# A change to a kernel

A Trainium2 kernel in raw Bass. Each change is traced through the code before it is run; then its result is given, and at the end why.

## The inputs

From the reference program:

~~~python
kernel_name = 'mk_sandwich_d1_jaxref_r4_9dda8c'
~~~

The reference program's inputs, by name, type and shape:

~~~text
L0_attn_x: float32 [1, 4096, 256]
L0_attn_ln1_g: float32 [256]
L0_attn_ln1_b: float32 [256]
L0_attn_ln2_g: float32 [256]
L0_attn_ln2_b: float32 [256]
L0_attn_att_mix_k: float32 [1, 1, 256]
L0_attn_att_mix_v: float32 [1, 1, 256]
L0_attn_att_mix_r: float32 [1, 1, 256]
L0_attn_time_decay: float32 [256]
L0_attn_time_first: float32 [256]
L0_attn_Wk: float32 [256, 256]
L0_attn_Wv: float32 [256, 256]
L0_attn_Wr: float32 [256, 256]
L0_attn_Wo: float32 [256, 256]
L0_attn_ffn_mix_k: float32 [1, 1, 256]
L0_attn_ffn_mix_r: float32 [1, 1, 256]
L0_attn_Wk_ffn: float32 [1024, 256]
L0_attn_Wr_ffn: float32 [256, 256]
L0_attn_Wv_ffn: float32 [256, 1024]
L0_ffn_w1s: float32 [256, 1024]
L0_ffn_w2s: float32 [256, 1024]
L0_ffn_w3s: float32 [1024, 256]
L0_ffn_W1: float32 [8, 256, 1024]
L0_ffn_W2: float32 [8, 256, 1024]
L0_ffn_W3: float32 [8, 1024, 256]
L0_ffn_Wg: float32 [256, 8]
~~~

## The kernel

This version passes the check below. Parts that the changes do not touch are left out, as marked.

~~~python
from contextlib import ExitStack
import concourse.bass as bass
from concourse import mybir
F32 = mybir.dt.float32
F16 = mybir.dt.float16
I32 = mybir.dt.int32
U32 = mybir.dt.uint32
ALU = mybir.AluOpType
ACT = mybir.ActivationFunctionType
AX = mybir.AxisListType
P = 128
T = 4096
C = 256
CT = C // P
F = 1024
FT = F // P
E = 8
CH = 256
TT = CH // P
# ... lines 20 to 27 stand in the diff
KS = 64.0
HS = 64.0
PIECE = CT * F
BIG = -1e38
GUS = 4
def wait(eng, sem, value):
    if not isinstance(value, int) or value > 0:
        eng.wait_ge(sem, value)
def build(nc, a):
    ctx = ExitStack()
    with ctx:
        def sb(name, shape, dt=F32):
            return ctx.enter_context(nc.sbuf_tensor(name, [P] + list(shape), dt))
# ... lines 41 to 43 left out
        def S(name):
            if name not in sems:
                sems[name] = ctx.enter_context(nc.semaphore(name))
            return sems[name]
        w_split = nc.dram_tensor("w_split", (E, P, 3, 2, PIECE), F16).ap()
        routed_rows = nc.dram_tensor("routed_rows", (E * REGION, ROW), F32).ap()
        small = {n: sb("w_" + n, [2, CT, C], F16) for n in ("k", "v", "r", "o", "fr")}
        w_fk = sb("w_fk", [2, CT, F], F16)
        w_fv = sb("w_fv", [2, FT, C], F16)
# ... lines 53 to 57 left out
        expert_w = [arena[:, b * 6 * PIECE:(b + 1) * 6 * PIECE].rearrange("p (m h n) -> p m h n", m=3, h=2)
# ... lines 59 to 62 left out
        rec_vec = sb("rec_vec", [3, CT])
        neg_decay = sb("neg_decay", [CT, CH])
        neg_half = sb("neg_half", [TT])
        eps = sb("eps", [TT])
        iota_e = sb("iota_e", [E])
        iota_s = sb("iota_s", [NS, E])
# ... lines 69 to 75 stand in the diff
        x_res = sb("x_res", tok)
        xa = [sb(f"xa{b}", tok) for b in range(2)]
        normed = sb("normed", tok)
        normed2 = sb("normed2", tok)
        xnT = [sb(f"xnT{b}", [CT, CH + 1]) for b in range(2)]
        xn2T = [sb(f"xn2T{b}", [CT, CH + 1]) for b in range(2)]
# ... lines 82 to 88 left out
        er = sb("er", chan)
        top = sb("top", [CT, CH + 1])
        aa = sb("aa", [CT, CH + 1])
        bb = sb("bb", [CT, CH + 1])
        dist = sb("dist", chan)
        den, now = mixed[0:2]
        ex = sb("ex", [4, CT, CH])
        rw_s = sb("rw_s", [2] + chan, F16)
# ... lines 97 to 102 stand in the diff
        rows = [sb(f"rows{b}", [TT, ROW]) for b in range(2)]
        xf_s = sb("xf_s", [2] + chan, F16)
        gu = [sb(f"gu{b}", [CH]) for b in range(GUS)]
# ... lines 106 to 108 left out
        logit = sb("logit", [TT, E])
        best = sb("best", [TT, 8])
        best_at = sb("best_at", [TT, 8], U32)
        best_f = sb("best_f", [TT])
        onehot = sb("onehot", [TT, E], F16)
        next_row = sb("next_row", [TT, E])
# ... lines 115 to 122 stand in the diff
        ones_row = sb("ones_row", [E])
        slot_f = sb("slot_f", [3, NS])
        behind, skipped = (b.rearrange("p k n -> p (k n)")[:, 0:NS * E].rearrange("p (s e) -> p s e", e=E)
# ... lines 126 to 129 left out
        slot_rest = [rows[b][:, 1, SHARED:] for b in range(2)]
        slot_xs = [mix_s[b][:, :, :, 0:P] for b in range(2)]
        slot_g = [ex[:, b].rearrange("p k n -> p (k n)") for b in range(2)]
        slot_h = [kf_s[:, :, :, b * P:(b + 1) * P] for b in range(2)]
# ... lines 134 to 136 left out
        tp = [ps(f"tp{b}", [CT, CH]) for b in range(2)]
        up = [ps(f"up{b}", [2, CH]) for b in range(4)]
        yp = [ps(f"yp{b}", tok) for b in range(2)]
        x_tok = a["x"].rearrange("o (c t p) d -> (o c) p t d", c=NC, p=P)
# ... lines 141 to 145 left out
        pieces = [(tiles(a[n]), CT, C, flat(small[w]))
# ... lines 147 to 161 left out
        def own_pieces(when, i, part=0):
# ... lines 163 to 169 left out
        def on(c):
            return not isinstance(c, int) or 0 <= c < NC
        def at_step(i, n):
            return isinstance(i, int) and i == n
        def chunk_steps(eng, step):
            turns = (NC - 4) // 2 - 1
            for i in range(-1, 4):
                step(i, i % 2, i // 2)
            with eng.Fori(0, turns) as turn:
                step(2 * turn + 4, 0, turn + 2)
                step(2 * turn + 5, 1, turn + 2)
            for i in range(4 + 2 * turns, NC + 2):
                step(i, i % 2, i // 2)
# ... lines 183 to 191 left out
        def is_slot(j):
            return not isinstance(j, int) or 0 <= j < NS
        block = ctx.enter_context(nc.Block())
        E_NOW, E_KEEP, E_OLD, E_DECAY = range(4)
        @block.sync
        def _(sp):
            def load_own(n):
                src, k, width, _ = pieces[n]
# ... lines 200 to 202 left out
                sp.dma_start(own_raw[b][:, 0:k * width].rearrange("p (k n) -> p k n", k=k),
                             src).then_inc(S(f"piece_in{b}"), 16)
            def load_expert(e, m):
                src = tiles(a[("W1", "W2", "W3")[m]][bass.ds(e, 1)].rearrange("e k n -> (e k) n"))
# ... lines 207 to 209 left out
                sp.dma_start(raw[m].rearrange("p (k n) -> p k n", k=(CT, CT, FT)[m]),
                             src).then_inc(S(f"piece_in{m}"), 16)
            def store_expert(e, m):
                wait(sp, S(f"expert_lo{m}"), e + 1)
                sp.dma_start(w_split[bass.ds(e, 1), :, m], cut[m % 2]).then_inc(S(f"expert_out{m}"), 16)
# ... lines 215 to 217 left out
            def zeros_behind_tokens():
                sp.wait_ge(S("zero_at"), 1)
                sp.wait_ge(S("zero_row"), 1)
                n = CH // P + 1
# ... lines 222 to 228 stand in the diff
                if on(i - 1):
                    wait(sp, S("x1"), i - 1)
                    sp.dma_start(x_res[:], x_tok[bass.ds(i - 1, 1)]).then_inc(S("x_res"), 16)
                if on(i + 2):
                    wait(sp, S("normed"), TT * (i + 2))
                    sp.dma_start(x_in[:], x_tok[bass.ds(i + 2, 1)]).then_inc(S("x_in"), 16)
# ... lines 235 to 238 left out
                if at_step(i, NC):
                    zeros_behind_tokens()
            chunk_steps(sp, step)
            sp.wait_ge(S("zeroed"), 16 * E)
        def three(pe, out, stat, mov, first, last):
            pe.matmul(out, stat(0), mov(0), start=first, stop=False)
            pe.matmul(out, stat(0), mov(1), start=False, stop=False)
            return pe.matmul(out, stat(1), mov(0), start=False, stop=last)
        @block.tensor
        def _(pe):
            def transposes(bank, src, done):
                for t in range(TT):
                    for k in range(CT):
                        m = pe.transpose(bank[:, k, t * P:(t + 1) * P], src[:, t, k * P:(k + 1) * P], ident[:])
                m.then_inc(S(done), 1)
            def channel_major(bank, weights, x, done):
# ... lines 255 to 258 left out
                m.then_inc(S(done), 1)
            def token_major(bank, x, w, tiles, done):
# ... lines 261 to 264 left out
                m.then_inc(S(done), 1)
            pe.wait_ge(S("ident"), 2)
            pe.wait_ge(S("triangle"), 3)
            def step(i, p, h):
# ... lines 269 to 274 left out
                def shared_up(f):
                    if f > 3:
                        if on(c1):
                            wait(pe, S("relu"), 4 * c1 + f - 3)
                        else:
                            wait(pe, S("gu"), FT * c2 + f - 3)
                    elif f and on(c0):
                        wait(pe, S(("key", "val", "er")[f - 1]), c0 + 1)
# ... lines 283 to 285 left out
                def channel_mix_up(q):
                    if on(c2):
                        wait(pe, S("gu"), FT * c2 + q + 1)
# ... lines 289 to 310 left out
                if on(c1):
                    wait(pe, S("normed2"), TT * (c1 + 1))
                    wait(pe, S("xnT"), CT * (c0 + 1) if on(c0) else CT * NC)
                    transposes(tp[1], normed2, "t2_mm")
                if on(c2):
                    wait(pe, S("xf"), TT * (c2 + 1))
# ... lines 317 to 351 left out
                if on(c1):
                    wait(pe, S("kf_lo"), 4 * (c1 + 1))
                    wait(pe, S("y_sh"), c1 - 1)
                    token_major(yp[1], kf_s, lambda s, k: w_fv[:, s, k, :], FT, "fv_mm")
                if on(c0):
                    if at_step(i, 0):
# ... lines 358 to 361 left out
                if on(c2):
                    if at_step(i, 2):
                        pe.wait_ge(S("piece_lo"), N_OWN)
                    wait(pe, S("sh_lo"), FT * (c2 + 1))
                    wait(pe, S("x3a"), c1 + 1 if on(c1) else NC)
                    token_major(yp[1], sh_s, lambda s, k: shared_w[:, 2, s, k * C:(k + 1) * C], FT, "sh_dn_mm")
            chunk_steps(pe, step)
            def slot_step(j, b, h):
                if is_slot(j + 1):
                    wait(pe, S(f"slot_x_in{1 - b}"), 16 * (h + b + 1))
                    wait(pe, S("slot_x_lo"), j)
                    for k in range(CT):
# ... lines 374 to 382 stand in the diff
                                f = q * FT // 2 + g
                                for k in range(CT):
                                    mm = three(pe, up[2 * q + m][:].rearrange("p k n -> p (k n)")[:, g * P:(g + 1) * P],
                                               lambda s: expert_w[b][:, m, s, k * F + f * P:k * F + (f + 1) * P],
# ... lines 387 to 393 stand in the diff
                        mm = three(pe, yp[1 - b][:, 0, :], lambda s: slot_h[1 - b][:, s, f, :],
                                   lambda s: expert_w[1 - b][:, 2, s, f * C:(f + 1) * C], f == 0, f == FT - 1)
                    mm.then_inc(S("slot_dn"), 1)
            pe.wait_ge(S("placed"), NC)
            pe.wait_ge(S("y_sh"), NC)
            slot_steps(pe, slot_step)
        @block.scalar
        def _(act):
            act.dma_start(rec_vec[:, 0, :], a["v_decay"]).then_inc(S("vec_in"), 16)
            act.dma_start(rec_vec[:, 2, :], a["v_first"]).then_inc(S("vec_in"), 16)
# ... lines 404 to 406 left out
            act.activation(rec_vec[:, 1, :], rec_vec[:, 0, :], ACT.Exp).then_inc(S("decay"), 1)
            def own_hi(n):
                _, k, width, dst = pieces[n]
                b = OWN_BUFFER[n]
                act.wait_ge(S(f"piece_in{b}"), 16 * own_in_raw(b, n + 1))
                act.activation(dst[:, 0, :], own_raw[b][:, 0:k * width], ACT.Copy,
                               scale=WS).then_inc(S("piece_hi"), 1)
            def expert_hi(e, m):
# ... lines 415 to 419 left out
                elif m == 1:
# ... lines 421 to 428 left out
            def channel_norm(dst, bank, g, b, c, mm, done, mixes, n_mix, halo):
                wait(act, S(mm), c + 1)
                wait(act, S(mixes), n_mix * CT * (c - 1))
                wait(act, S(halo), c)
# ... lines 433 to 438 stand in the diff
            def step(i, p, h):
                c0, c1, c2 = i, i - 1, i - 2
                def sh_hi(f):
                    wait(act, S("gu"), FT * c2 + f + 1)
                    wait(act, S("sh_dn_mm"), c2)
                    act.activation(sh_s[:, 0, f, :], gu[f % GUS][:], ACT.Copy).then_inc(S("sh_hi"), 1)
                def gelu(f):
                    wait(act, S("sh_up_mm"), FT * c2 + f + 1)
                    wait(act, S("sh_lo"), FT * c2 + f + 1 - GUS)
                    act.activation(gu[f % GUS][:], up[(3 + f) % 4][:, 0, :], ACT.Gelu,
                                   scale=1 / WS).then_inc(S("gelu"), 1)
                def kf(q):
                    n = 4 * c1 + q
                    r = relu_k[q % 2]
                    wait(act, S("fk_mm"), n + 1)
                    wait(act, S("kf_lo"), n - 1)
                    act.activation(r[:], up[(11 + q) % 4][:], ACT.Relu, scale=KS ** 0.5 / WS).then_inc(S("relu"), 1)
                    wait(act, S("relu"), n + 1)
                    act.activation(r[:], r[:], ACT.Square).then_inc(S("kf"), 1)
# ... lines 458 to 469 stand in the diff
                    wait(act, S("rw_lo"), c0)
                    wait(act, S("k_mm"), c0 + 1)
# ... lines 472 to 474 left out
                if on(c1):
                    channel_norm(xn2T[1 - p], tp[1], G2, B2, c1, "t2_mm", "xn2T", "mix2", 2, "halo2")
                if on(c2):
                    wait(act, S("t4_mm"), c2 + 1)
                    wait(act, S("sh_up_mm"), FT * c2)
                    act.activation(xf_s[:, 0], tp[0][:], ACT.Copy).then_inc(S("xf_hi"), 1)
                if on(c0):
                    wait(act, S("r_mm"), c0 + 1)
                    act.activation(er[:], up[2][:], ACT.Exp, scale=-1 / WS).then_inc(S("er"), 1)
                    wait(act, S("dist"), c0 + 1)
                    for n, v in ((E_OLD, 2), (E_DECAY, 1)):
                        for k in range(CT):
                            act.activation(ex[:, n, k, :], dist[:, k, :], ACT.Relu,
                                           bias=rec_vec[:, v, k:k + 1]).then_inc(S("above"), 1)
                    wait(act, S("below0"), 4 * (c0 + 1))
                    act.activation(ex[:, 0:2], ex[:, 0:2], ACT.Exp).then_inc(S("exps"), 1)
# ... lines 491 to 494 left out
                if on(c0):
                    wait(act, S("above"), 4 * (c0 + 1))
                    act.activation(ex[:, 2:4], ex[:, 2:4], ACT.Exp, scale=-1.0).then_inc(S("exps"), 1)
# ... lines 498 to 506 stand in the diff
                if on(c0):
                    wait(act, S("rw"), c0 + 1)
# ... lines 509 to 515 stand in the diff
                    act.activation(gate_r[:], yp[0][:], ACT.Tanh, scale=0.5 / WS).then_inc(S("sig"), 1)
                if on(i + 1):
                    for m in range(3):
                        wait(act, S("mix"), CT * (3 * (i + 1) + m + 1))
                        wait(act, S(("k", "v", "r")[m] + "_mm"), i + 1)
                        act.activation(mix_s[m][:, 0], mixed[m][:], ACT.Copy).then_inc(S("mix_hi"), 1)
                for n in own_pieces(OWN_HI, i, 2):
# ... lines 523 to 528 stand in the diff
                    act.activation(rows[p][:, :, SHARED:SHARED + C], yp[1][:], ACT.Copy,
                                   scale=1 / (WS * HS)).then_inc(S("y_sh"), 1)
            def mix2_hi(c1):
                wait(act, S("fk_mm"), 4 * c1)
# ... lines 533 to 571 stand in the diff
                                       scale=1 / WS).then_inc(S("slot_gelu"), 1)
                        wait(act, S("slot_g"), 2 * j + q + 1)
                        wait(act, S("slot_dn"), j - 1)
# ... lines 575 to 585 stand in the diff
            def held(sem, value):
                wait(dve, sem, value)
                if not isinstance(value, int):
                    dve.memset(hold_dve[:], 0.0)
            dve.memset(neg_half[:], -0.5).then_inc(S("const"), 1)
            dve.memset(eps[:], EPS).then_inc(S("const"), 1)
            def own_lo(n):
                _, k, width, dst = pieces[n]
                dve.wait_ge(S("piece_hi"), n + 1)
                dve.scalar_tensor_tensor(out=dst[:, 1, :], in0=own_raw[OWN_BUFFER[n]][:, 0:k * width],
                                         scalar=WS, in1=dst[:, 0, :], op0=ALU.mult,
                                         op1=ALU.subtract).then_inc(S("piece_lo"), 1)
            def expert_lo(e, m):
                wait(dve, S("expert_hi"), 3 * e + m + 1)
                dve.scalar_tensor_tensor(out=cut[m % 2][:, 1, :], in0=raw[m], scalar=WS, in1=cut[m % 2][:, 0, :],
                                         op0=ALU.mult, op1=ALU.subtract).then_inc(S(f"expert_lo{m}"), 1)
            def moments(n, src, c):
                for t in range(TT):
                    dve.bn_stats(stats[n][:, t, :], src[:, t, :]).then_inc(S(f"stats{n}"), 1)
                held(S(f"stats{n}"), TT * (c + 1))
                for t in range(TT):
                    dve.bn_aggr(mv[n][:, t, :], stats[n][:, t, :]).then_inc(S(f"mv{n}"), 1)
            def normalized(dst, src, n, factor, done):
                for t in range(TT):
                    dve.tensor_scalar(dst[:, t, :], src[:, t, :], mv[n][:, t, 0:1], inv[n][:, factor, t:t + 1],
                                      ALU.subtract, ALU.mult).then_inc(S(done), 1)
# ... lines 612 to 619 left out
            def halo(buf, c, b, done, norm):
                wait(dve, S(norm), CT * (c + 1))
                last = 0 if isinstance(c, int) and c == 0 else CH
                dve.tensor_copy(buf[b][:, :, 0:1], buf[1 - b][:, :, last:last + 1]).then_inc(S(done), 1)
            def mix0(c, b):
                x = xnT[b]
                wait(dve, S("delta"), c + 1)
                for m in range(3):
                    for k in range(CT):
                        dve.scalar_tensor_tensor(out=mixed[m][:, k, :], in0=delta[:, k, :],
                                                 scalar=vec[:, MK + m, k:k + 1], in1=x[:, k, 0:CH],
                                                 op0=ALU.mult, op1=ALU.add).then_inc(S("mix"), 1)
            def mix2(c, b):
                x = xn2T[b]
                wait(dve, S("delta2"), c + 1)
                wait(dve, S("kf_lo"), 4 * c)
                for m in (1, 0):
                    for k in range(CT):
                        dve.scalar_tensor_tensor(out=mixed2[m][:, k, :], in0=delta2[:, k, :],
                                                 scalar=vec[:, FK + m, k:k + 1], in1=x[:, k, 0:CH],
                                                 op0=ALU.mult, op1=ALU.add).then_inc(S("mix2"), 1)
            def mix2_lo(c):
                for m in (1, 0):
                    wait(dve, S("mix2_hi"), 2 * c + 2 - m)
                    dve.tensor_tensor(mix2_s[m][:, 1], mixed2[m][:], mix2_s[m][:, 0],
                                      ALU.subtract).then_inc(S("mix2_lo"), 1)
            def carry_and_top(c):
                for st in (top, aa, bb):
                    dve.tensor_copy(st[:, :, 0:1], st[:, :, CH:CH + 1]).then_inc(S("carry"), 1)
                wait(dve, S("key"), c + 1)
                wait(dve, S("carry"), 3 * (c + 1))
                for k in range(CT):
                    dve.tensor_tensor_scan(out=top[:, k, 1:CH + 1], data0=neg_decay[:, k, :], data1=key[:, k, :],
                                           initial=top[:, k, 0:1], op0=ALU.add, op1=ALU.max).then_inc(S("top"), 1)
            def distances(c):
                wait(dve, S("top"), CT * (c + 1))
                dve.tensor_tensor(dist[:], key[:], top[:, :, 0:CH], ALU.subtract).then_inc(S("dist"), 1)
            def held_below_zero(c):
                wait(dve, S("dist"), c + 1)
                for n, v in ((E_NOW, 2), (E_KEEP, 1)):
                    for k in range(CT):
                        dve.tensor_scalar(ex[:, n, k, :], dist[:, k, :], rec_vec[:, v, k:k + 1], 0.0,
                                          ALU.add, ALU.min).then_inc(S("below0"), 1)
            def recurrence_b(c):
                wait(dve, S("exps"), 2 * (c + 1))
                wait(dve, S("val"), c + 1)
                dve.tensor_tensor(dist[:], ex[:, E_KEEP], val[:], ALU.mult).then_inc(S("kept"), 1)
                for k in range(CT):
                    dve.tensor_tensor_scan(out=bb[:, k, 1:CH + 1], data0=ex[:, E_DECAY, k, :],
                                           data1=ex[:, E_KEEP, k, :], initial=bb[:, k, 0:1], op0=ALU.mult,
                                           op1=ALU.add).then_inc(S("bb"), 1)
            def recurrence_a(c):
                wait(dve, S("kept"), c + 1)
                for k in range(CT):
                    dve.tensor_tensor_scan(out=aa[:, k, 1:CH + 1], data0=ex[:, E_DECAY, k, :],
                                           data1=dist[:, k, :], initial=aa[:, k, 0:1], op0=ALU.mult,
# ... lines 676 to 697 stand in the diff
                wait(dve, S("rw_hi"), c + 1)
                dve.tensor_tensor(rw_s[:, 1], val[:], rw_s[:, 0], ALU.subtract).then_inc(S("rw_lo"), 1)
            def x2_moments(c, b):
                wait(dve, S("wo_mm"), c + 1)
                dve.scalar_tensor_tensor(out=x2[:], in0=yp[0][:], scalar=1 / WS, in1=xa[b][:], op0=ALU.mult,
                                         op1=ALU.add).then_inc(S("x2"), 1)
                wait(dve, S("x2"), c + 1)
                moments(1, x2, c)
            def ln2(c):
                wait(dve, S("inv1"), c + 1)
                wait(dve, S("t2_mm"), c)
                normalized(normed2, x2, 1, 1, "normed2")
            def x3_moments(c):
                wait(dve, S("sig"), c + 1)
                wait(dve, S("fv_mm"), c + 1)
                dve.scalar_tensor_tensor(out=gate_r[:], in0=gate_r[:], scalar=1.0, in1=yp[1][:],
                                         op0=ALU.add, op1=ALU.mult).then_inc(S("x3a"), 1)
                wait(dve, S("x3a"), c + 1)
                dve.scalar_tensor_tensor(out=gate_r[:], in0=gate_r[:], scalar=0.5 / (WS * KS), in1=x2[:],
                                         op0=ALU.mult, op1=ALU.add).then_inc(S("x3"), 1)
                wait(dve, S("x3"), c + 1)
                moments(2, gate_r, c)
            def x1_moments(c, b, h):
# ... lines 721 to 724 left out
                wait(dve, S(f"scattered{b}"), 16 * TT * h)
                x1 = rows[b][:, :, X1:X1 + C]
                dve.tensor_tensor(x1, gate_r[:], x_res[:], ALU.add).then_inc(S("x1"), 1)
                wait(dve, S("x1"), c + 1)
                moments(3, x1, c)
                if not isinstance(c, int) or c >= 2:
                    dve.tensor_scalar(rows[b][:, :, ID:ID + 1], rows[b][:, :, ID:ID + 1], float(2 * CH), None,
                                      ALU.add).then_inc(S("ids"), 1)
            def xf(c, b):
# ... lines 734 to 750 stand in the diff
            def placing(c, b, h):
                flat_rank = tp[0][:, 1, 0:TT * E].rearrange("p (t e) -> p t e", t=TT)
                total = tp[0][:, 1, TT * E:2 * TT * E].rearrange("p (t e) -> p t e", t=TT)
                wait(dve, S("rank_mm"), c + 1)
                wait(dve, S("next_row"), c)
                dve.tensor_tensor(place[:], flat_rank, next_row[:], ALU.add).then_inc(S("place"), 1)
                dve.tensor_tensor(next_row[:], total, next_row[:], ALU.add).then_inc(S("next_row"), 1)
                wait(dve, S("place"), 2 * c + 1)
                dve.tensor_tensor(place[:], place[:], onehot[:], ALU.mult).then_inc(S("place"), 1)
                wait(dve, S("place"), 2 * c + 2)
                dve.tensor_reduce(row_f[:], place[:], AX.X, ALU.add).then_inc(S("row_f"), 1)
                wait(dve, S("row_f"), c + 1)
                wait(dve, S(f"scattered{b}"), 16 * TT * h)
                dve.tensor_copy(row_of[b][:], row_f[:]).then_inc(S("placed"), 1)
# ... lines 765 to 767 left out
            dve.memset(bb[:], 0.0).then_inc(S("state0"), 1)
# ... lines 769 to 772 left out
            dve.wait_ge(S("decay"), 1)
            dve.wait_ge(S("state0"), 6)
            for k in range(CT):
                dve.tensor_scalar(neg_decay[:, k, :], neg_decay[:, k, :], rec_vec[:, 1, k:k + 1], None,
                                  ALU.subtract).then_inc(S("neg_decay"), 1)
# ... lines 778 to 783 left out
            def step(i, p, h):
                c0, c1, c2 = i, i - 1, i - 2
                def shared(*fs):
                    if on(c2):
                        for f in fs:
                            wait(dve, S("gelu"), FT * c2 + f + 1)
                            dve.scalar_tensor_tensor(out=gu[f % GUS][:], in0=up[(3 + f) % 4][:, 1, :],
                                                     scalar=HS / WS, in1=gu[f % GUS][:], op0=ALU.mult,
                                                     op1=ALU.mult).then_inc(S("gu"), 1)
# ... lines 793 to 795 left out
                if on(c2):
                    wait(dve, S("xf_hi"), c2 + 1)
                    dve.tensor_tensor(xf_s[:, 1], tp[0][:], xf_s[:, 0], ALU.subtract).then_inc(S("xf_lo"), 1)
# ... lines 799 to 802 left out
                if on(i + 1) and not at_step(i, -1):
# ... lines 804 to 811 left out
                if on(i + 1) and not at_step(i, -1):
# ... lines 813 to 821 left out
                    recurrence_den(c0)
                if on(c2):
                    placing(c2, p, h - 1)
# ... lines 825 to 831 stand in the diff
                    expert_lo(e, m)
                if on(i + 1):
                    halo(xnT, i + 1, 1 - p, "halo", "xnT")
                if on(c0):
                    rw_lo(c0)
                shared(4, 5)
# ... lines 838 to 843 stand in the diff
                    x3_moments(c1)
                if on(c0):
                    x2_moments(c0, p)
# ... lines 847 to 850 left out
                if on(c1):
                    xf(c1, 1 - p)
# ... lines 853 to 858 stand in the diff
                route = S("route")
                count = [0]
# ... lines 861 to 867 left out
                dve.wait_ge(S("next_row"), NC)
                then(dve.tensor_tensor(expert_row[:, TOKENS, :], next_row[:, 0, :], region_row[:, 0, :],
                                       ALU.subtract))
                before()
                then(dve.tensor_scalar(expert_row[:, TOKENS, :], expert_row[:, TOKENS, :], float(P - 1), None,
                                       ALU.add))
# ... lines 874 to 909 left out
                dve.tensor_copy(slot_expert[:], slot_f[:, EXPERT, :]).then_inc(S("slot_table"), 1)
                dve.tensor_copy(slot_row[:], slot_f[:, FIRST, :]).then_inc(S("slot_table"), 1)
            chunk_steps(dve, step)
            def slot_step(j, b, h):
# ... lines 914 to 928 left out
                if is_slot(j):
                    for q in range(2):
                        wait(dve, S("slot_gelu"), 2 * j + q + 1)
                        dve.scalar_tensor_tensor(out=slot_g[q], in0=up[2 * q + 1][:].rearrange("p k n -> p (k n)"),
                                                 scalar=HS / WS, in1=slot_g[q], op0=ALU.mult,
                                                 op1=ALU.mult).then_inc(S("slot_g"), 1)
                if is_slot(j - 1):
                    n, o = j - 1, 1 - b
                    wait(dve, S("slot_dn"), n + 1)
                    wait(dve, S(f"slot_rest_in{o}"), 16 * (h + b))
                    dve.scalar_tensor_tensor(out=slot_sum[o], in0=yp[o][:, 0, :], scalar=1 / (WS * HS),
                                             in1=slot_rest[o][:, 0:C], op0=ALU.mult,
                                             op1=ALU.add).then_inc(S("slot_sum"), 1)
# ... lines 942 to 947 left out
        def _(pool):
            def held(sem, value):
                wait(pool, sem, value)
                if not isinstance(value, int):
                    pool.tensor_tensor(hold_pool[:], eps[:, 0:1], eps[:, 1:2], ALU.add)
# ... lines 953 to 956 left out
            pool.wait_ge(S("const"), 2)
            def inverse(n, c, twice=False):
# ... lines 959 to 962 left out
                done = S(f"inv{n}")
                pool.tensor_tensor(v[:, 0, :], mv[n][:, :, 1], eps[:], ALU.add).then_inc(s, 1)
                wait(pool, s, k + 1)
                if not twice:
                    pool.tensor_tensor(v[:, 1, :], v[:, 0, :], neg_half[:], ALU.pow).then_inc(done, 1)
# ... lines 968 to 970 left out
                pool.tensor_tensor(v[:, 2, :], v[:, 1, :], v[:, 1, :], ALU.mult).then_inc(s, 1)
                wait(pool, s, k + 3)
                pool.tensor_tensor(v[:, 3, :], v[:, 2, :], mv[n][:, :, 1], ALU.mult).then_inc(s, 1)
                wait(pool, s, k + 4)
                pool.tensor_tensor(v[:, 2, :], v[:, 3, :], eps[:], ALU.add).then_inc(s, 1)
# ... lines 976 to 978 left out
                pool.tensor_tensor(v[:, 5, :], v[:, 4, :], v[:, 1, :], ALU.mult).then_inc(done, 1)
            def difference(out, x, c, halo_done, mixes, n_mix, norm, done):
# ... lines 981 to 983 left out
                pool.tensor_tensor(out[:], x[:, :, 1:CH + 1], x[:, :, 0:CH], ALU.subtract).then_inc(S(done), 1)
# ... lines 985 to 987 left out
            pool.iota(iota_s[:], [[1, NS], [0, E]], base=0, channel_multiplier=0, **small_ints).then_inc(S("iotas"), 1)
            pool.iota(region_row[:], [[0, TT], [REGION, E]], base=0, channel_multiplier=0,
# ... lines 990 to 1001 stand in the diff
            pool.affine_select(out=below[:], in_=below[:], compare_op=ALU.is_gt, fill=0.0, base=0,
                               pattern=[[1, P]], channel_multiplier=-1).then_inc(S("triangle"), 1)
            pool.wait_ge(S("rows0"), 4)
            def step(i, p, h):
                c0, c1, c2 = i, i - 1, i - 2
                def sh_lo(f):
                    wait(pool, S("sh_hi"), FT * c2 + f + 1)
                    pool.tensor_tensor(sh_s[:, 1, f, :], gu[f % GUS][:], sh_s[:, 0, f, :],
                                       ALU.subtract).then_inc(S("sh_lo"), 1)
                def mix_lo(m):
                    wait(pool, S("mix_hi"), 3 * (i + 1) + m + 1)
                    pool.tensor_tensor(mix_s[m][:, 1], mixed[m][:], mix_s[m][:, 0],
                                       ALU.subtract).then_inc(S("mix_lo"), 1)
                if on(c1):
                    difference(delta2, xn2T[1 - p], c1, "halo2", "mix2", 2, "xn2T", "delta2")
                if on(i + 1) and not at_step(i, -1):
                    inverse(0, i + 1, True)
                if on(c0):
                    wait(pool, S("exps"), 2 * c0 + 1)
                    wait(pool, S("val"), c0 + 1)
                    pool.tensor_tensor(now[:], ex[:, E_NOW], val[:], ALU.mult).then_inc(S("now"), 1)
                for e, m in early_piece(i, p, h):
# ... lines 1024 to 1037 stand in the diff
                    for f in range(4, FT):
                        sh_lo(f)
                if on(i + 1):
                    for m in range(3):
                        mix_lo(m)
                if on(c1):
                    inverse(2, c1)
                if on(c0):
# ... lines 1046 to 1056 stand in the diff
                            out=routed_rows, out_offset=bass.IndirectOffsetOnAxis(ap=row_of[p][:, t:t + 1], axis=0),
                            in_=rows[p][:, t, :], in_offset=None).then_inc(S(f"scattered{p}"), 16)
            chunk_steps(pool, step)
            def slot_step(j, b, h):
                if is_slot(j - 2):
                    n = j - 2
                    wait(pool, S("slot_mv"), n + 1)
                    pool.tensor_tensor(inv[b][:, 0, 0:1], mv[b][:, 0, 1:2], eps[:, 0:1],
                                       ALU.add).then_inc(S("slot_eps"), 1)
# ... lines 1066 to 1069 left out
                    held(S("slot_done"), n + 1)
                    pool.indirect_dma_start(
                        out=out_rows, out_offset=bass.IndirectOffsetOnAxis(ap=slot_id[b], axis=0),
                        in_=slot_out[b], in_offset=None, bounds_check=T - 1,
                        oob_is_err=False).then_inc(S(f"slot_stored{b}"), 16)
                if is_slot(j):
                    for q in range(2):
                        wait(pool, S("slot_h_hi"), 2 * j + q + 1)
                        hs = slot_h[b][:, :, q * FT // 2:(q + 1) * FT // 2, :]
                        pool.tensor_tensor(hs[:, 1], slot_g[q].rearrange("p (f n) -> p f n", n=P), hs[:, 0],
                                           ALU.subtract).then_inc(S("slot_h_lo"), 1)
# ... lines 1081 to 1086 left out
def kernel(**inputs):
# ... lines 1088 to 1099 left out
    for name, value in given.items():
        value = _np.ascontiguousarray(value)
# ... lines 1102 to 1108 left out
~~~

## The check

Each version is built for the chip and then run in the instruction-level simulator with its race detector on. The run must end, and the outputs must be finite and agree with the reference within bounds. A version can fail by a data race, a semaphore race, a deadlock, NaN or inf, wrong values, a read of memory that it has not written, or a refusal by the build. The simulator fills memory that was never written with NaN and refuses most reads of bytes that still belong to an earlier tile.

## Change 1, to the kernel above

~~~diff
--- before.py
+++ after.py
@@ -20,8 +20,9 @@
 NC = T // CH
 NS = (T + E * (P - 1)) // P
 REGION = T + CH + P
-ROW = 3 * C + 4
-XF, SHARED, X1, ID = 0, C, 2 * C, 3 * C
+PART = C + 4
+ROW = 3 * PART
+XF, SHARED, X1, ID = 0, PART, PART + C, PART + 2 * C
 NO_TOKEN = 2 * T
 EPS = 1e-5
 WS = 64.0
@@ -69,7 +70,6 @@
         region_row = sb("region_row", [TT, E])
         below = sb("below", [P], F16)
         ones = sb("ones", [P], F16)
-        zero_row = sb("zero_row", [ROW])
         tok = [TT, C]
         chan = [CT, CH]
         x_in = sb("x_in", tok)
@@ -97,6 +97,7 @@
         x2 = sb("x2", tok)
         gate_r = sb("gate_r", tok)
         relu_k = [sb(f"relu_k{b}", chan) for b in range(2)]
+        zero_row = ex.rearrange("p n k c -> p (n k c)")[:, 0:ROW]
         mixed2 = relu_k
         kf_s = sb("kf_s", [2, FT, CH], F16)
         sh_s = sb("sh_s", [2, FT, CH], F16)
@@ -115,8 +116,11 @@
         place = sb("place", [TT, E])
         row_f = sb("row_f", [TT])
         row_of = [sb(f"row_of{b}", [TT], U32) for b in range(2)]
+        part_of = sb("part_of", [3, TT], U32)
+        part_f = sb("part_f", [3, TT])
         hold_dve = sb("hold_dve", [1])
         hold_pool = sb("hold_pool", [1])
+        warm = sb("warm", [1])
         expert_row = sb("expert_row", [4, E])
         expert_int = sb("expert_int", [2, E], I32)
         zero_at = sb("zero_at", [E], I32)
@@ -222,7 +226,7 @@
                 for e in range(E):
                     at = sp.value_load(zero_at[0:1, e:e + 1], min_val=0, max_val=E * REGION - n * P)
                     sp.dma_start(routed_rows[bass.ds(at, n * P)].rearrange("(n p) d -> p n d", p=P),
-                                 zero_row[:].unsqueeze(1).broadcast_to([P, n, ROW])).then_inc(S("zeroed"), 16)
+                                 zero_row.unsqueeze(1).broadcast_to([P, n, ROW])).then_inc(S("zeroed"), 16)
             def step(i, p, h):
                 for n in own_pieces(OWN_LOADS, i):
                     load_own(n)
@@ -374,9 +378,9 @@
                         m = pe.transpose(tp[1 - b][:, k, 0:P], slot_x[1 - b][:, k * P:(k + 1) * P], ident[:])
                     m.then_inc(S("slot_t"), 1)
                 if is_slot(j):
-                    wait(pe, S(f"slot_w12_{b}"), 16 * (h + 1))
                     wait(pe, S("slot_x_lo"), j + 1)
                     for q in range(2):
+                        wait(pe, S(f"slot_w{q}_{b}"), 16 * (h + 1))
                         wait(pe, S("slot_g"), 2 * j + q - 1)
                         for m in range(2):
                             for g in range(FT // 2):
@@ -387,7 +391,7 @@
                                                lambda s: slot_xs[b][:, s, k, :], k == 0, k == CT - 1)
                         mm.then_inc(S("slot_up"), 1)
                 if is_slot(j - 1):
-                    wait(pe, S(f"slot_w3_{1 - b}"), 16 * (h + b))
+                    wait(pe, S(f"slot_w2_{1 - b}"), 16 * (h + b))
                     wait(pe, S("slot_h_lo"), 2 * j)
                     wait(pe, S("slot_sum"), j - 2)
                     for f in range(FT):
@@ -433,6 +437,8 @@
                 for k in range(CT):
                     act.activation(dst[:, k, 1:CH + 1], bank[:, k, :], ACT.Identity, bias=vec[:, b, k:k + 1],
                                    scale=vec[:, g, k:k + 1]).then_inc(S(done), 1)
+            act.activation(warm[:], rec_vec[:, 0, 0:1], ACT.Exp).then_inc(S("decay"), 1)
+            act.wait_ge(S("decay"), 2)
             for n in own_pieces(OWN_HI, -2):
                 own_hi(n)
             act.wait_ge(S("state0"), 6)
@@ -458,12 +464,11 @@
                     wait(act, S("kf"), n + 1)
                     wait(act, S("fv_mm"), c1)
                     act.activation(kf_s[:, 0, 2 * q:2 * q + 2, :], r[:], ACT.Copy).then_inc(S("kf_hi"), 1)
-                def gelus(first, last):
+                def gelus(first, last, highs):
                     for f in range(first, last):
                         gelu(f)
-                        if f > first:
+                        if first < f <= first + highs:
                             sh_hi(f - 1)
-                    sh_hi(last - 1)
                 for n in own_pieces(OWN_HI, i, 0):
                     own_hi(n)
                 if on(c0):
@@ -498,9 +503,14 @@
                 for n in own_pieces(OWN_HI, i, 1):
                     own_hi(n)
                 if on(c2):
-                    gelus(0, 4)
-                if on(c1):
-                    for q in range(4):
+                    gelus(0, 4, 2)
+                if on(c1):
+                    kf(0)
+                if on(c2):
+                    sh_hi(2)
+                    sh_hi(3)
+                if on(c1):
+                    for q in range(1, 4):
                         kf(q)
                 if on(i + 1):
                     channel_norm(xnT[1 - p], tp[1], G1, B1, i + 1, "t0_mm", "xnT", "mix", 3, "halo")
@@ -509,7 +519,8 @@
                     wait(act, S("wo_mm"), c0)
                     act.activation(rw_s[:, 0], val[:], ACT.Copy).then_inc(S("rw_hi"), 1)
                 if on(c2):
-                    gelus(4, FT)
+                    gelus(4, FT, 4)
+                    sh_hi(FT - 1)
                 if on(c1):
                     wait(act, S("r2_mm"), c1 + 1)
                     wait(act, S("x3n"), TT * c1)
@@ -523,6 +534,10 @@
                     own_hi(n)
                 for e, m in early_piece(i + 1, 1 - p, h + p):
                     expert_hi(e, m)
+                if at_step(i, NC + 1):
+                    first_slots()
+                if on(c0):
+                    act.activation(warm[:], warm[:], ACT.Exp)
                 if on(c2):
                     wait(act, S("sh_dn_mm"), c2 + 1)
                     wait(act, S(f"scattered{p}"), 16 * TT * (h - 1))
@@ -533,39 +548,50 @@
                 for m in (1, 0):
                     wait(act, S("mix2"), CT * (2 * c1 + 2 - m))
                     act.activation(mix2_s[m][:, 0], mixed2[m][:], ACT.Copy).then_inc(S("mix2_hi"), 1)
-            chunk_steps(act, step)
-            act.wait_ge(S("slot_table"), 2)
-            for m in range(3):
-                act.wait_ge(S(f"expert_out{m}"), 16 * E)
-            act.wait_ge(S("sh_dn_mm"), NC)
-            act.wait_ge(S("t2_mm"), NC)
             def expert_of(n):
                 return act.value_load(slot_expert[0:1, bass.ds(n, 1)], min_val=0, max_val=E - 1)
             def rows_of(n):
                 return bass.ds(act.value_load(slot_row[0:1, bass.ds(n, 1)], min_val=0, max_val=E * REGION - P), P)
-            def load_weights(n, b, first, last, sem, used, value):
+            def load_weights(n, b, part, used, value):
                 e = expert_of(n)
                 fresh = None
                 if not isinstance(n, int) or n >= 2:
                     fresh = e != expert_of(n - 2)
                 wait(act, S(used), value)
-                act.dma_start(expert_w[b][:, first:last], w_split[bass.ds(e, 1), :, first:last],
-                                     cond=fresh).then_inc(S(f"{sem}_{b}"), 16)
+                if part == 2:
+                    dst, src = expert_w[b][:, 2], w_split[bass.ds(e, 1), :, 2]
+                else:
+                    def half(w):
+                        return w.rearrange("p m h (k n) -> p (m h k) n", k=CT)[:, :, part * F // 2:(part + 1) * F // 2]
+                    dst = half(expert_w[b][:, 0:2])
+                    src = half(w_split[bass.ds(e, 1), :, 0:2].rearrange("e p m h n -> (e p) m h n"))
+                act.dma_start(dst, src, cond=fresh).then_inc(S(f"slot_w{part}_{b}"), 16)
             def load_x(n, b):
                 act.dma_start(slot_x[b], routed_rows[rows_of(n), XF:XF + C]).then_inc(S(f"slot_x_in{b}"), 16)
+            def first_slots():
+                act.wait_ge(S("slot_table"), 2)
+                for m in range(3):
+                    act.wait_ge(S(f"expert_out{m}"), 16 * E)
+                for n in range(2):
+                    for part in range(2):
+                        load_weights(n, n, part, "sh_up_mm", FT * NC)
+                act.wait_ge(S("scattered_xf"), 16 * TT)
+                act.wait_ge(S("scattered0"), 16 * TT * (NC // 2))
+                act.wait_ge(S("scattered1"), 16 * TT * (NC // 2 - 1))
+                for n in range(2):
+                    load_x(n, n)
+            chunk_steps(act, step)
             def slot_step(j, b, h):
                 if is_slot(j + 1):
-                    load_weights(j + 1, 1 - b, 0, 2, "slot_w12", "slot_up", 2 * j)
                     wait(act, S("slot_t"), j + 2)
                     act.activation(slot_xs[1 - b][:, 0], tp[1 - b][:, :, 0:P], ACT.Copy).then_inc(S("slot_x_hi"), 1)
                 if is_slot(j + 3):
                     load_x(j + 3, 1 - b)
                 if is_slot(j):
-                    load_weights(j, b, 2, 3, "slot_w3", "slot_dn", j - 1)
-                    at = rows_of(j)
-                    wait(act, S("slot_done"), j - 1)
-                    act.dma_start(slot_rest[b], routed_rows[at, SHARED:]).then_inc(S(f"slot_rest_in{b}"), 16)
+                    load_weights(j, b, 2, "slot_dn", j - 1)
                     for q in range(2):
+                        if is_slot(j + 2):
+                            load_weights(j + 2, b, q, "slot_up", 2 * j + q + 1)
                         wait(act, S("slot_up"), 2 * j + q + 1)
                         wait(act, S("slot_h_lo"), 2 * j + q - 1)
                         act.activation(slot_g[q], up[2 * q][:].rearrange("p k n -> p (k n)"), ACT.Gelu,
@@ -575,11 +601,11 @@
                         act.activation(slot_h[b][:, 0, q * FT // 2:(q + 1) * FT // 2, :],
                                        slot_g[q].rearrange("p (f n) -> p f n", n=P),
                                        ACT.Copy).then_inc(S("slot_h_hi"), 1)
-            act.wait_ge(S("zeroed"), 16 * E)
-            for b in range(2):
-                act.wait_ge(S(f"scattered{b}"), 16 * TT * (NC // 2))
-            for n in range(2):
-                load_x(n, n)
+                    if at_step(j, 0):
+                        act.wait_ge(S("scattered_rest"), 16 * TT * 2)
+                    at = rows_of(j)
+                    wait(act, S("slot_done"), j - 1)
+                    act.dma_start(slot_rest[b], routed_rows[at, SHARED:]).then_inc(S(f"slot_rest_in{b}"), 16)
             slot_steps(act, slot_step)
         @block.vector
         def _(dve):
@@ -676,22 +702,22 @@
                                            op1=ALU.add).then_inc(S("aa"), 1)
             def recurrence_den(c):
                 wait(dve, S("bb"), CT * (c + 1))
-                dve.tensor_tensor(den[:], ex[:, E_OLD], bb[:, :, 0:CH], ALU.mult).then_inc(S("old_den"), 1)
-                wait(dve, S("old_den"), c + 1)
-                dve.tensor_tensor(den[:], den[:], ex[:, E_NOW], ALU.add).then_inc(S("den"), 1)
-                wait(dve, S("den"), c + 1)
+                dve.tensor_tensor(den[:], ex[:, E_OLD], bb[:, :, 0:CH], ALU.mult).then_inc(S("denominator"), 1)
+                wait(dve, S("denominator"), 4 * c + 1)
+                dve.tensor_tensor(den[:], den[:], ex[:, E_NOW], ALU.add).then_inc(S("denominator"), 1)
+                wait(dve, S("denominator"), 4 * c + 2)
                 wait(dve, S("er"), c + 1)
                 dve.scalar_tensor_tensor(out=er[:], in0=er[:], scalar=1.0, in1=den[:], op0=ALU.add,
-                                         op1=ALU.mult).then_inc(S("den_sig"), 1)
-                wait(dve, S("den_sig"), c + 1)
-                dve.reciprocal(er[:], er[:]).then_inc(S("rec"), 1)
+                                         op1=ALU.mult).then_inc(S("denominator"), 1)
+                wait(dve, S("denominator"), 4 * c + 3)
+                dve.reciprocal(er[:], er[:]).then_inc(S("denominator"), 1)
             def recurrence_num(c):
                 wait(dve, S("aa"), CT * (c + 1))
                 dve.tensor_tensor(dist[:], ex[:, E_OLD], aa[:, :, 0:CH], ALU.mult).then_inc(S("old"), 1)
                 wait(dve, S("old"), c + 1)
                 wait(dve, S("now"), c + 1)
                 dve.tensor_tensor(val[:], now[:], dist[:], ALU.add).then_inc(S("num"), 1)
-                wait(dve, S("rec"), c + 1)
+                wait(dve, S("denominator"), 4 * c + 4)
                 wait(dve, S("num"), c + 1)
                 dve.tensor_tensor(val[:], val[:], er[:], ALU.mult).then_inc(S("rw"), 1)
             def rw_lo(c):
@@ -734,17 +760,18 @@
                 wait(dve, S("inv3"), c + 1)
                 normalized(rows[b][:, :, XF:XF + C], rows[b][:, :, X1:X1 + C], 3, 1, "xf")
             def gate(c):
+                CHOICE = 2 * TT + 2
                 wait(dve, S("gate_mm"), c + 1)
-                dve.tensor_copy(logit[:], tp[0][:, 0, 0:TT * E]).then_inc(S("logit"), 1)
-                held(S("logit"), c + 1)
+                dve.tensor_copy(logit[:], tp[0][:, 0, 0:TT * E]).then_inc(S("choice"), 1)
+                held(S("choice"), CHOICE * c + 1)
                 for t in range(TT):
-                    dve.max(best[:, t, :], logit[:, t, :]).then_inc(S("best"), 1)
-                held(S("best"), TT * (c + 1))
+                    dve.max(best[:, t, :], logit[:, t, :]).then_inc(S("choice"), 1)
+                held(S("choice"), CHOICE * c + 1 + TT)
                 for t in range(TT):
-                    dve.max_index(best_at[:, t, :], best[:, t, :], logit[:, t, :]).then_inc(S("best_at"), 1)
-                wait(dve, S("best_at"), TT * (c + 1))
-                dve.tensor_copy(best_f[:], best_at[:, :, 0]).then_inc(S("best_f"), 1)
-                wait(dve, S("best_f"), c + 1)
+                    dve.max_index(best_at[:, t, :], best[:, t, :], logit[:, t, :]).then_inc(S("choice"), 1)
+                wait(dve, S("choice"), CHOICE * c + 1 + 2 * TT)
+                dve.tensor_copy(best_f[:], best_at[:, :, 0]).then_inc(S("choice"), 1)
+                wait(dve, S("choice"), CHOICE * (c + 1))
                 for t in range(TT):
                     dve.tensor_scalar(onehot[:, t, :], iota_e[:], best_f[:, t:t + 1], None,
                                       ALU.is_equal).then_inc(S("onehot"), 1)
@@ -825,7 +852,11 @@
                 if at_step(i, NC):
                     zeros_after()
                 if at_step(i, NC + 1):
-                    slot_table()
+                    for part in range(3):
+                        dve.tensor_scalar(part_f[:, part, :], row_f[:], 3.0, float(part), ALU.mult,
+                                          ALU.add).then_inc(S("part_f"), 1)
+                    dve.wait_ge(S("part_f"), 3)
+                    dve.tensor_copy(part_of[:], part_f[:]).then_inc(S("parts"), 1)
                 if on(c0):
                     recurrence_num(c0)
                 for e, m in late_piece(i, p, h):
@@ -838,6 +869,8 @@
                 if on(i + 1):
                     mix0(i + 1, 1 - p)
                 shared(6, 7)
+                if at_step(i, NC + 1):
+                    slot_table()
                 for n in own_pieces(OWN_LO, i, 1):
                     own_lo(n)
                 if on(c1):
@@ -853,6 +886,9 @@
                 for n in own_pieces(OWN_LO, i, 2):
                     own_lo(n)
             def zeros_after():
+                dve.wait_ge(S("num"), NC)
+                dve.wait_ge(S("denominator"), 4 * NC)
+                dve.memset(zero_row, 0.0).then_inc(S("zero_row"), 1)
                 dve.wait_ge(S("next_row"), NC - 1)
                 dve.tensor_copy(zero_at[:], next_row[:, 0, :]).then_inc(S("zero_at"), 1)
             def slot_table():
@@ -990,12 +1026,11 @@
                       **small_ints).then_inc(S("iotas"), 1)
             pool.memset(ones_row[:], 1.0).then_inc(S("iotas"), 1)
             for b in range(2):
-                pool.memset(rows[b][:, :, ID:ROW], 0.0).then_inc(S("rows0"), 1)
+                pool.memset(rows[b][:, :, :], 0.0).then_inc(S("rows0"), 1)
             pool.wait_ge(S("rows0"), 2)
             for b in range(2):
                 pool.iota(rows[b][:, :, ID:ID + 1], [[P, TT], [0, 1]], base=b * CH - NO_TOKEN, channel_multiplier=1,
                           **small_ints).then_inc(S("rows0"), 1)
-            pool.memset(zero_row[:], 0.0).then_inc(S("zero_row"), 1)
             pool.memset(ones[:], 1.0).then_inc(S("triangle"), 1)
             pool.memset(below[:], 1.0).then_inc(S("triangle"), 1)
             pool.wait_ge(S("triangle"), 2)
@@ -1024,14 +1059,21 @@
                     wait(pool, S("expert_hi"), 3 * e + m + 1)
                     pool.tensor_tensor(cut[m % 2][:, 1, :], raw[m], cut[m % 2][:, 0, :],
                                        ALU.subtract).then_inc(S(f"expert_lo{m}"), 1)
-                if on(c2):
-                    for f in range(4):
-                        sh_lo(f)
-                if on(c1):
-                    for q in range(4):
-                        wait(pool, S("kf_hi"), 4 * c1 + q + 1)
-                        pool.tensor_tensor(kf_s[:, 1, 2 * q:2 * q + 2, :], relu_k[q % 2][:],
-                                           kf_s[:, 0, 2 * q:2 * q + 2, :], ALU.subtract).then_inc(S("kf_lo"), 1)
+                def kf_lo(q):
+                    wait(pool, S("kf_hi"), 4 * c1 + q + 1)
+                    pool.tensor_tensor(kf_s[:, 1, 2 * q:2 * q + 2, :], relu_k[q % 2][:],
+                                       kf_s[:, 0, 2 * q:2 * q + 2, :], ALU.subtract).then_inc(S("kf_lo"), 1)
+                if on(c2):
+                    sh_lo(0)
+                    sh_lo(1)
+                if on(c1):
+                    kf_lo(0)
+                if on(c2):
+                    sh_lo(2)
+                    sh_lo(3)
+                if on(c1):
+                    for q in range(1, 4):
+                        kf_lo(q)
                 if on(i + 1):
                     difference(delta, xnT[1 - p], i + 1, "halo", "mix", 3, "xnT", "delta")
                 if on(c2):
@@ -1046,11 +1088,23 @@
                     inverse(1, c0)
                 if on(c1):
                     inverse(3, c1)
-                if on(c2):
+                def scatter_part(part, done):
+                    for t in range(TT):
+                        pool.indirect_dma_start(
+                            out=routed_rows.rearrange("r (n d) -> (r n) d", n=3),
+                            out_offset=bass.IndirectOffsetOnAxis(ap=part_of[:, part, t:t + 1], axis=0),
+                            in_=rows[p][:, t, part * PART:(part + 1) * PART], in_offset=None).then_inc(S(done), 16)
+                if at_step(i, NC + 1):
+                    wait(pool, S("xf"), TT * (c2 + 1))
+                    pool.wait_ge(S("zeroed"), 16 * E)
+                    pool.wait_ge(S("parts"), 1)
+                    scatter_part(0, "scattered_xf")
+                    pool.wait_ge(S("y_sh"), c2 + 1)
+                    scatter_part(1, "scattered_rest")
+                    scatter_part(2, "scattered_rest")
+                elif on(c2):
                     wait(pool, S("placed"), c2 + 1)
                     wait(pool, S("xf"), TT * (c2 + 1))
-                    if at_step(i, NC + 1):
-                        pool.wait_ge(S("zeroed"), 16 * E)
                     held(S("y_sh"), c2 + 1)
                     for t in range(TT):
                         pool.indirect_dma_start(
~~~

### Trace

1. The hunks, in order.
 - Row layout becomes PART=260, ROW=780, XF=0, SHARED=260, X1=516, ID=772.
 - `zero_row` becomes a view of `ex`. New buffers are `part_of`, `part_f` and `warm`.
 - PE waits on `slot_w{q}_{b}` and `slot_w2_{1 - b}`.
 - ACT gets a `warm` Exp at start, a new order of `sh_hi` and `kf`, `first_slots()` at i=NC+1, and a `warm` Exp in each chunk.
 - Slot weights load in halves, and `slot_rest` loads later.
 - DVE merges semaphores into `denominator` and `choice`, computes `part_of`, moves `slot_table()`, and memsets `zero_row`.
 - Pool memsets all of `rows`, splits `kf_lo`, and scatters the last chunk in three parts.

2. Layout. The parts are columns 0:260, 260:520 and 520:780. ID−SHARED = 772−260 = 512 = 2C, the same distance as before, so offsets inside `slot_rest` keep their meaning. Columns 256:260 have no data writer, and `pool.memset(rows[b][:, :, :], 0.0)` writes them.

3. Does the wider memset race with DVE's first X1 write? Pool executes `pool.wait_ge(S("rows0"), 4)` before its steps. At i=−1 it raises `delta`, and DVE `mix0` waits on `delta` at 1 or more. X1 is first written at i=1, so the chain orders it.

4. `zero_row` covers 780 of the 2048 floats of `ex`: all of E_NOW (512) and 268 of E_KEEP. Past ACT's in-place Exp over `ex[:, 0:2]`, the E_NOW readers are Pool `now` and DVE `den`. Past the same Exp, the E_KEEP readers are `kept` and the `bb` scan. `dve.wait_ge(S("num"), NC)` implies `now` and `aa`, and `aa` follows `kept`. `denominator` at 4*NC implies `bb`. No chunk writes `ex` at i=16, since `on(16)` is false. The next writer is the slot Gelu into `slot_g`. It follows ACT's `scattered_xf` wait, which follows Pool's `zeroed` wait, so the SP read of zeros is complete.

5. Merged counts. `denominator` rises four per chunk, and its waits are 4c+1 to 4c+4. For c=0 they are 1 to 4, for c=7 they are 29 to 32, and for c=15 they are 61 to 64. `choice` rises 1+2+2+1=6 per chunk, and its waits are 6c+1, 6c+3, 6c+5 and 6c+6. Both agree. Whether an omitted line still waits on an old name cannot be seen.

6. ACT order. `gelus(0, 4, 2)` issues gelu0, gelu1, hi0, gelu2, hi1, gelu3. Then come kf0, hi2, hi3 and kf1 to kf3. Pool runs lo0, lo1, kf_lo0, lo2, lo3 and kf_lo1 to kf_lo3, so the counts stay in index order. kf(0) needs `fk_mm`, and the printed prerequisites include `gu` but not `sh_hi(2)`. `gelus(4, FT, 4)` followed by `sh_hi(FT - 1)` issues hi4 to hi7. No cycle is visible.

7. The last chunk is i=17, p=1, h=8, all Python integers. `part_f` = 3*row+part, at most about 107520, which is exact in fp32. `placing` waited on `row_f`, and the conversion waits on `part_f` at 3. Each part view is [P, 260], matching `(r n) d`. `scattered_xf` gets 2*16=32 and is waited on at 32. `scattered_rest` gets 64 and is waited on at 64. `scattered0` reaches 8*32 and `scattered1` 7*32, exactly the waits in `first_slots`.

8. Does `first_slots` deadlock? ACT waits on `slot_table`, `expert_out`, `sh_up_mm` at 128, and `scattered_xf`. The last gelus precede it on ACT, so DVE can finish `shared(6,7)` and `slot_table`. Pool sends the XF part before it waits on `y_sh`. ACT raises `y_sh` afterwards. The printed lines show no cycle. The removed `t2_mm` wait is covered by ACT's own `channel_norm` at i=16.

9. Weight halves. The view is p by (m h k)=8 by 512, with merging strides. PE reads columns k*F+f*P, where q=0 covers 0:512 and q=1 covers 512:1024. The refill for j+2 waits on `slot_up` at 2j+q+1, which is the completion of that same half. At j=0, q=0 that is 1, and at j=5, q=1 it is 12. Each half semaphore gets one 16 per slot of a parity, matching 16*(h+1). Part 2 waits on `slot_dn` at j−1, and its first load follows `y_sh`, hence `sh_dn_mm` at 16. Aliases inside `arena` are in omitted lines.

10. `slot_rest` now loads after the q loop. DVE first reads it one slot later, and PE's down product does not need it. At j=0 `scattered_rest` at 64 protects both the DRAM rows and `rows[1]`. Is `load_x` too early? It reads only XF:XF+C, whose last writes are covered by step 7.

11. `warm`. The first Exp reads `rec_vec[:, 0, 0:1]`, and ACT waits on `decay` at 2. Is the unsignalled `act.activation(warm[:], warm[:], ACT.Exp)` ordered against the next chunk's? ACT queues are strict FIFO (PSUM, engine and sequencer instructions), and at i+1 `kf` waits on ACT's own later `relu`. The order holds.

12. What values does `warm` take? Nothing resets it, and `on(c0)` is true 16 times. With v = `v_decay` it starts at exp(v). Even if that were 0, the chunks give 1, 2.72, 15.2, about 3.8e6, and then exp(3.8e6), far above the fp32 range. By i=4 at the latest the result is +inf. The Trainium skill's ScalarE page gives Exp +Inf→+Inf, so it stays there through i=15. A larger start overflows sooner. No clamp or scale appears on the line.

13. Does that inf reach an output? `warm` has no other printed reader, so the kernel's results should stay finite. Whether the run is stopped depends on whether non-finite intermediate writes are refused.

14. Weighing. The scatter, the `ex` alias, the half loads and the merged counts close on printed lines. The one definite fault is the repeated Exp, which makes an inf on every schedule by the fifth chunk, before any slot work. The forecast is a non-finite value on the way. The main doubt is that the value is scratch and never read outside itself.

Verdict before the run: it produces NaN or inf (chance of passing: 46 in 100).

### Result

The version produced NaN or inf.

~~~text
NonfiniteError: dt.float32@warm_set:[[1, 128], [1, 1]]_acted has 15 nonfinite elements, 11.71875%
~~~

## Trying a fix

Steps 12 and 14 found it: `warm[:]` feeds its own `ACT.Exp` in each chunk, with no reset. The message names float32 `warm_set`, with 15 nonfinite of 128 elements; the lanes differ because `v_decay` seeds them. A bounded input that no chunk rewrites would repair it; `rec_vec[:, 0, 0:1]` already serves the first Exp.

~~~diff
--- before.py
+++ after.py
@@ -538,5 +538,5 @@
                     first_slots()
                 if on(c0):
-                    act.activation(warm[:], warm[:], ACT.Exp)
+                    act.activation(warm[:], rec_vec[:, 0, 0:1], ACT.Exp)
                 if on(c2):
                     wait(act, S("sh_dn_mm"), c2 + 1)
~~~

Every chunk now writes exp of the same `v_decay` column, a value that the passing kernel already computes into `rec_vec[:, 1, :]`, so nothing grows. No count or size changes, and the read of `warm` after its own write disappears. The column's load was awaited before the first Exp. The remaining risk is a fault hidden so far: the three-part scatter beside early `load_x` reads, the half-weight views, or aliases in left-out lines. Chance of passing: 77 in 100.

The patched version passed the check.

The run confirms that the repeated Exp was the fault the check met; the patched version was not run on a chip. The patch cures the growth itself, since each Exp now reads `rec_vec[:, 0, 0:1]`, and it keeps the warm-up Exp in every chunk. The result stays finite only while exp(`v_decay`) does. That the column's load "was awaited before the first Exp" is likely, but its wait is in left-out lines.

## Why change 1 failed

The deciding rule comes from the message: a nonfinite activation result is refused even in a scratch tile. Before the change there was no `warm` tile, and no printed activation iterated Exp on its own output from chunk to chunk. No printed line but its own Exp reads `warm`, so on a chip the inf should stay in that tile and leave the outputs alone.

The trace in hindsight. The forecast was right. Step 12 decided it by unrolling the recurrence, and step 13 noted that no output reads the tile. The message settles the doubt left in step 13, "whether non-finite intermediate writes are refused", for an activation's result: it is. Its count fits "A larger start overflows sooner". Step 5 (old semaphore names), step 6 (PE prerequisites) and step 9 (`arena` aliases) rested partly on left-out lines. The patched version keeps those parts, and its pass on the simulator supports them there, though no run tested them alone.

To carry over. When a change adds a dummy activation to keep a function table loaded, check whether its output is its own next input, and iterate the value over all trips. This checker refuses a nonfinite activation result even in a tile that nothing else reads.
